# A change to a kernel

A Trainium2 kernel in raw Bass. Each change is traced through the code before it is run; then its result is given, and at the end why.

## The inputs

From the reference program:

~~~python
kernel_name = 'mk_macaron_d1_jaxref_r8_4f13b4'
~~~

The reference program's inputs, by name, type and shape:

~~~text
L0_attn_x: float32 [4, 1024, 128]
L0_attn_Wq: float32 [128, 128]
L0_attn_Wk: float32 [128, 128]
L0_attn_Wv: float32 [128, 128]
L0_attn_Wo: float32 [128, 128]
L0_attn_gamma: float32 [128]
L0_attn_beta: float32 [128]
L0_attn_Wg1: float32 [128, 8]
L0_attn_Wg2: float32 [8, 128]
L0_ffn_Wr: float32 [8, 128]
L0_ffn_br: float32 [8]
L0_ffn_W1: float32 [8, 512, 128]
L0_ffn_b1: float32 [8, 512]
L0_ffn_W2: float32 [8, 128, 512]
L0_ffn_b2: float32 [8, 128]
~~~

## The kernel

This version passes the check below. Parts that the changes do not touch are left out, as marked.

~~~python
from collections import namedtuple
from contextlib import ExitStack
import numpy as np
import concourse.bass as bass
from concourse import mybir
F32 = mybir.dt.float32
BF16 = mybir.dt.bfloat16
I32 = mybir.dt.int32
ALU = mybir.AluOpType
ACT = mybir.ActivationFunctionType
AX_X = mybir.AxisListType.X
P = 128
BATCH, SEQ, D = 4, 1024, 128
STEPS = SEQ // P
TOKEN_TILES = BATCH * STEPS
EXPERTS, FF = 8, 512
FB = FF // P
SPLIT = ((3, 5), (4, 4))
LAYERS, GROUPS = len(SPLIT), 2
# ... lines 20 to 31 left out
UNIT = list_units()
LAYER_TILES = UNIT[GROUPS].start
MAX_TILES = max(u.tiles for u in UNIT)
MAX_SLOTS = max(u.slots for u in UNIT)
# ... lines 36 to 44 stand in the diff
RING = 24
W1_BUFS = 4
LOAD_SEMS = 8
SCATTER_SEMS = 12
ROUND = 1.5 * 2.0 ** 23
RSQRT_MAGIC = float(0x5F3759DF + 0x00800000)
# ... lines 51 to 57 stand in the diff
    CONST[_name] = (_at, _width)
    _at += _width
CONST_W = _at
Step = namedtuple("Step", "n par")
BIAS_W = FF + D
def step(k):
    return Step(k, k % 2)
def wait(eng, sem, value):
    if value > 0:
        eng.wait_ge(sem, value)
class Chain:
    def __init__(self, eng, sem):
        self.eng, self.sem, self.k = eng, sem, 0
# ... lines 71 to 74 left out
def build(nc, x, w1t, bias, w2t, wrt, br, wqkv, wg1t, wg2, wo, gamma, beta, decay, const, out):
    with ExitStack() as ctx:
        def sb(name, shape, dt=F32):
            return ctx.enter_context(nc.sbuf_tensor(name, shape, dt))
        def pb(name, shape=(P, 512)):
            return ctx.enter_context(nc.psum_tensor(name, list(shape), F32))
        def sem(name):
            return ctx.enter_context(nc.semaphore(name))
# ... lines 83 to 99 left out
        decay_sb = sb("decay_sb", [P, HEADS * P])
# ... lines 101 to 103 left out
        wqkv_sb = sb("wqkv_sb", [P, 3 * D])
        wo_sb = sb("wo_sb", [P, D])
        wg_sb = sb("wg_sb", [P, D])
        gb_sb = sb("gb_sb", [P, 2])
        upper_bf = sb("upper_bf", [P, P], BF16)
        ones_bf = sb("ones_bf", [P, P], BF16)
# ... lines 110 to 123 stand in the diff
        o_gT = sb("o_gT", [P, BATCH * P])
        wg1_sb, wg2_sb = o_gT[0:HD, 0:D], o_gT[0:HD, D:2 * D]
        carry = sb("carry", [P, BATCH * D])
# ... lines 127 to 145 left out
        AHEAD, OUTPUT, ROUTED = 0, BATCH, 2 * BATCH
        LN_W = max(3 * BATCH, MAX_TILES)
        st = sb("st", [P, LN_W, 6])
        mean2, var, yy, tt, uu = (sb(n, [P, LN_W]) for n in ("mean2", "var", "yy", "tt", "uu"))
        rstd = [sb(f"rstd{i}", [P, LN_W]) for i in range(2)]
        shift = [sb(f"shift{i}", [P, LN_W]) for i in range(2)]
        bank = [pb(f"bank{i}") for i in range(8)]
        def cst(name, rows_=P):
            a, w = CONST[name]
            return const_sb[0:rows_, a:a + w]
        ident = cst("ident")
        per_batch = lambda ap, w=D: ap.rearrange("p (b d) -> p b d", b=BATCH)
        rows_v = rows[:, :].rearrange("p (t w) -> p t w", w=ROW)
        row_of = lambda t: rows[:, t * ROW:(t + 1) * ROW]
        x_of = lambda t: rows[:, t * ROW:t * ROW + D]
        n_of = lambda t: normed[:, t * D:(t + 1) * D]
        x_of_step = lambda s: rows_v[:, s * BATCH:(s + 1) * BATCH, 0:D]
        in_ring = lambda G, lo=0, hi=ROW: ring[:, G % RING * ROW + lo:G % RING * ROW + hi]
        ids_in_ring = lambda G: in_ring(G, ID_AT, ID_AT + 1).bitcast(I32)
        x_loaded = [sem(f"x_loaded{c}") for c in range(STEPS)]
        const_loaded, decay_loaded = sem("const_loaded"), sem("decay_loaded")
# ... lines 167 to 172 left out
        rnT_ready, rnT_copied, rows_kept = sem("rnT_ready"), sem("rnT_copied"), sem("rows_kept")
        logits_ready, logits_added = sem("logits_ready"), sem("logits_added")
        logits_added0 = [sem(f"logits_added0_{g}") for g in range(GROUPS)]
        ln_chain0 = [sem(f"ln_chain0_{g}") for g in range(GROUPS)]
# ... lines 177 to 180 left out
        slot_loaded = [sem(f"slot_loaded{r}") for r in range(LOAD_SEMS)]
        scattered = [sem(f"scattered{r}") for r in range(SCATTER_SEMS)]
        w1_loaded = [sem(f"w1_loaded{r}") for r in range(W1_BUFS)]
        xT_ready, xT_copied, b1_copied, slot_normed = sem("xT_ready"), sem("xT_copied"), sem("b1_copied"), sem("slot_normed")
        up_a, up_b, relu_a, relu_b = sem("up_a"), sem("up_b"), sem("relu_a"), sem("relu_b")
# ... lines 186 to 202 stand in the diff
        EARLY_SCATTERS = 6
        ROUTE_TURN = SPLIT[1][0] - 1 + 3
        xT_bank, bank_a, bank_b, y_bank = bank[0], bank[1], bank[2], bank[6]
        counts_bank = bank[5]
        router_bank = [bank[4], bank[7]]
        SMALL = 11
        wait_scattered = lambda eng, G: eng.wait_ge(scattered[G % SCATTER_SEMS], 16 * (G // SCATTER_SEMS + 1))
# ... lines 210 to 224 stand in the diff
            by_step = lambda ap: ap.rearrange("(b c p) d -> p c b d", b=BATCH, p=P)
            x_v, x1_v = by_step(x), by_step(x1)
            for c in range(STEPS):
                sp.dma_start(x_of_step(c), x_v[:, c]).then_inc(x_loaded[c], 16)
            def fill_slots(u):
                sp.dma_start(slots_in[u].rearrange("(p t) w -> p t w", p=P),
                             fill[:, :].unsqueeze(1).to_broadcast([P, UNIT[u].slots, ROW])).then_inc(slots_filled[u], 16)
# ... lines 232 to 283 left out
            for G in range(LAYERS * LAYER_TILES - SCATTER_SEMS, LAYERS * LAYER_TILES):
                wait_scattered(sp, G)
        @block.gpsimd
        def _(pool):
            pool.memset(fill[:, 0:ID_AT], 0.0).then_inc(fill_ready, 1)
            pool.memset(fill[:, ID_AT + 1:ROW], 0.0).then_inc(fill_ready, 1)
# ... lines 290 to 295 stand in the diff
                wait(pool, paused, k - 1)
                pool.memset(scratch[k % 2][:, :], 0.0).then_inc(paused, 1)
                pauses[0] += 1
            def sort_rows(u):
                unit = UNIT[u]
                pool.wait_ge(rows_kept, unit.layer * STEPS + (unit.first + unit.tiles) // BATCH)
# ... lines 302 to 311 left out
            def scatter(first, end):
                for G in range(first, end):
                    pool.wait_ge(y_done, G + 1)
                    if G >= SCATTER_SEMS:
                        wait_scattered(pool, G - SCATTER_SEMS)
                    pause()
                    pool.indirect_dma_start(
# ... lines 319 to 330 stand in the diff
                                   cst("carry_mask").unsqueeze(1).to_broadcast([P, BATCH, D]),
                                   ALU.mult).then_inc(delta_masked, 1)
# ... lines 333 to 355 stand in the diff
            scatter(LAYER_TILES + EARLY_SCATTERS, LAYERS * LAYER_TILES)
        @block.scalar
        def _(act):
# ... lines 359 to 362 left out
            nc.scalar.activation(gateT[0][:, 0:1], cst("decay_c"), ACT.Silu).then_inc(table_loaded, 1)
            def normalise(dst, src, par, col, done):
                for b in range(BATCH):
                    nc.scalar.activation(dst[:, b * D:(b + 1) * D], src(b), ACT.Identity,
                                         bias=shift[par][:, col + b:col + b + 1],
                                         scale=rstd[par][:, col + b:col + b + 1]).then_inc(done, 1)
# ... lines 369 to 372 left out
            def expert_pass(l, between):
# ... lines 374 to 385 left out
                def relu_first(G):
                    act.wait_ge(up_a, G + 1)
                    act.wait_ge(b1_copied, G + 1)
                    wait(act, down_done, G - 1)
                    for f in range(2):
                        last = nc.scalar.activation(hT_a[G % 2][:, f * P:(f + 1) * P], bank_a[:, f * P:(f + 1) * P], ACT.Relu,
                                                    bias=b1_cur[G % 2][:, f:f + 1])
                    last.then_inc(relu_a, 1)
                for G in range(base - 1, end):
                    if G - base in between:
                        between[G - base]()
                    if G + 1 < end:
                        copy_b1(G + 1)
# ... lines 399 to 420 stand in the diff
                nc.scalar.activation(gateT[s.par][:, :], bank[6][:, :], ACT.Tanh, scale=0.5).then_inc(gate_done, 1)
            def normalise_output(k):
                act.wait_ge(ln_ready, ln_turn(k) + 1)
                wait(act, onT_ready, k - 1)
                normalise(o_n, lambda b: o_all[:, b * D:(b + 1) * D], k % 2, OUTPUT, on_done)
# ... lines 426 to 432 stand in the diff
                for b in range(BATCH):
                    t, col = (k - 2) * BATCH + b, ROUTED + b
                    last = nc.scalar.activation(n_of(t), x_of(t), ACT.Identity,
                                                bias=shift[k % 2][:, col:col + 1], scale=rstd[k % 2][:, col:col + 1])
                tiles, cols = slice((k - 2) * BATCH, (k - 1) * BATCH), slice(ROUTED, ROUTED + BATCH)
                nc.scalar.activation(rows_v[:, tiles, SCALE_AT], rstd[k % 2][:, cols], ACT.Copy)
                nc.scalar.activation(rows_v[:, tiles, SHIFT_AT], shift[k % 2][:, cols], ACT.Copy).then_inc(rows_kept, 1)
# ... lines 440 to 472 stand in the diff
                    last = nc.scalar.activation(n_of(t), x_of(t), ACT.Identity, bias=shift[1][:, col:col + 1],
                                                scale=rstd[1][:, col:col + 1])
                last.then_inc(rows_kept, 1)
            act.wait_ge(table_loaded, 1)
            for r in range(SPLIT[0][0]):
                route_copy(r, r % 2, bank[r % 2])
            act.wait_ge(ln_chain0[1], SMALL + 2)
# ... lines 480 to 487 left out
            nc.scalar.activation(b1_t[:, :].rearrange("p (e f) -> p f e", f=FB),
                                 bank[7][:, D:D + EXPERTS * FB].rearrange("p (f e) -> p f e", f=FB),
                                 ACT.Copy).then_inc(wg_copied, 1)
            act.wait_ge(wg_copied, 1)
            expert_pass(0, {45: lambda: first_ahead(0)})
            first_ahead(1)
# ... lines 494 to 499 stand in the diff
                6: lambda: route_copy(STEPS + 6, 0, bank[4]), 9: lambda: normalise_routed(9),
                11: lambda: route_copy(STEPS + 7, 1, bank[4])})
        @block.vector
        def _(dve):
            def tile_stats(col, src, tiles=BATCH):
                for b in range(tiles):
                    last = nc.vector.bn_stats(st[:, col + b, :], src(b))
                return last
# ... lines 508 to 627 left out
            def expert_pass(l, between):
# ... lines 629 to 640 left out
                def relu_second(G):
# ... lines 642 to 644 left out
                    for f in range(2):
                        last = nc.vector.tensor_scalar(hT_b[G % 2][:, f * P:(f + 1) * P], bank_b[:, f * P:(f + 1) * P],
                                                       b1_cur[G % 2][:, 2 + f:3 + f], 0.0, ALU.add, ALU.max)
                    last.then_inc(relu_b, 1)
                def add_y(G):
                    dve.wait_ge(down_done, G + 1)
                    dve.wait_ge(biased, G + 1)
                    nc.vector.scalar_tensor_tensor(out=in_ring(G, 0, D), in0=y_bank[:, 0:D], scalar=0.5, in1=in_ring(G, 0, D),
                                                   op0=ALU.mult, op1=ALU.add).then_inc(y_done, 1)
                normalise_slot(base)
                for G in range(base - 1, end + 1):
# ... lines 656 to 659 left out
                    if G + 1 < end:
                        add_b2(G + 1)
                    if base <= G < end:
# ... lines 663 to 697 stand in the diff
                wait(dve, wo_ready, s.n)
                nc.vector.scalar_tensor_tensor(out=o_gT[:, :], in0=gateT[s.par][:, :], scalar=1.0, in1=o_nT[:, :],
                                               op0=ALU.add, op1=ALU.mult).then_inc(gated, 1)
            def residual(s):
                dve.wait_ge(wo_ready, s.n + 1)
                nc.vector.scalar_tensor_tensor(out=x_of_step(s.n), in0=per_batch(bank[7][:, :]), scalar=0.5, in1=x_of_step(s.n),
                                               op0=ALU.mult, op1=ALU.add).then_inc(res_done, 1)
            res_tile = lambda s: lambda b: x_of(s * BATCH + b)
            def first_stats():
                for c in range(2):
                    dve.wait_ge(x_loaded[c], 32)
                    last = tile_stats(c * BATCH, res_tile(c))
                last.then_inc(ln_chain, 1)
            def turn_small(k, first, end, lo, hi):
                for i in range(first, end):
                    small(i, lo, hi, k % 2, ln_chain, ln_turn(k) * (SMALL + 1), ln_ready)
            def output_stats(k):
                dve.wait_ge(o_done, k)
                return tile_stats(OUTPUT, lambda b: o_all[:, b * D:(b + 1) * D])
            def residual_stats(k):
                residual(step(k - 2))
                dve.wait_ge(res_done, k - 1)
                tile_stats(ROUTED, res_tile(k - 2)).then_inc(ln_chain, 1)
# ... lines 721 to 764 stand in the diff
            nc.vector.tensor_copy(ones_bf[:, :], cst("ones")).then_inc(bf_ready, 1)
            nc.vector.tensor_copy(rows_v[:, :, ID_AT].bitcast(I32), cst("token")).then_inc(ids_ready, 1)
            dve.wait_ge(router_loaded, 32)
# ... lines 768 to 774 left out
            dve.wait_ge(b2_loaded, 16)
            nc.vector.tensor_scalar(b2_sb[:, :], b2_sb[:, :], 0.5, None, ALU.mult).then_inc(b2_halved, 1)
# ... lines 777 to 782 stand in the diff
                    route(2)
            both = (OUTPUT, ROUTED + BATCH)
            expert_pass(1, {
                0: lambda: (output_stats(8), residual_stats(8), turn_small(8, 0, SMALL + 1, *both)),
                2: lambda: router_bias(5), 4: lambda: gate(step(7)), 5: lambda: residual_stats(9),
# ... lines 788 to 792 left out
        def _(pe):
            mm = nc.tensor.matmul
# ... lines 795 to 802 left out
            def transpose4(dst, src, done):
                for b in range(BATCH):
                    last = nc.tensor.transpose(dst[:, b * P:(b + 1) * P], src(b), ident)
                last.then_inc(done, 1)
# ... lines 807 to 817 left out
            def expert_pass(l, between):
# ... lines 819 to 828 left out
                def up(G):
                    pe.wait_ge(xT_copied, G + 1)
                    pe.wait_ge(w1_loaded[G % W1_BUFS], 16 * (G // W1_BUFS + 1))
                    for half, (to, before, done) in enumerate(((bank_a, relu_a, up_a), (bank_b, relu_b, up_b))):
                        wait(pe, before, G)
                        for f in range(2):
                            last = mm(to[:, f * P:(f + 1) * P], w1_ring[G % W1_BUFS][:, (2 * half + f) * P:(2 * half + f + 1) * P],
                                      slot_xT[G % 2][:, :], start=True, stop=True)
                        last.then_inc(done, 1)
                def down(G):
# ... lines 839 to 841 left out
                    for f in range(FB):
                        h = (hT_a, hT_b)[f // 2][G % 2]
                        last = mm(y_bank[:, 0:D], h[:, f % 2 * P:(f % 2 + 1) * P], w2_sb[:, bass.ds(expert[G] + f * D, D)],
                                  start=(f == 0), stop=(f == FB - 1))
                    last.then_inc(down_done, 1)
                for G in range(base - 1, end + 1):
# ... lines 848 to 852 left out
                    if G > base:
                        down(G - 1)
# ... lines 855 to 911 stand in the diff
                for b in range(BATCH):
                    last = mm(bank[7][:, b * D:(b + 1) * D], o_gT[:, b * P:(b + 1) * P], wo_sb[:, :], start=True, stop=True)
                last.then_inc(wo_ready, 1)
# ... lines 915 to 949 stand in the diff
            pe.wait_ge(router_loaded, 32)
            for g in range(GROUPS):
                for k in range(SPLIT[0][g] + 1):
                    r = UNIT[g].first // BATCH + k
                    if k < SPLIT[0][g]:
                        pe.wait_ge(rows_kept, r + 1)
                        wait(pe, rnT_copied, r - 1)
# ... lines 957 to 967 left out
            for f in range(FB):
                last = nc.tensor.transpose(bank[7][:, D + f * EXPERTS:D + (f + 1) * EXPERTS], b1_rows[:, f * P:(f + 1) * P],
                                           ident[0:EXPERTS, 0:EXPERTS])
            last.then_inc(wg_ready, 1)
            pe.wait_ge(wg_copied, 1)
            pe.wait_ge(w2_loaded, 16)
# ... lines 974 to 989 stand in the diff
                2: lambda: out_transpose(step(7)), 4: lambda: (out_product(step(7)), route_transpose(step(6))),
                5: lambda: route(6), 9: lambda: route_transpose(step(7)), 10: lambda: route(7),
                11: lambda: route_counts(3)})
def head_slopes():
    start = 2.0 ** (-2.0 ** (-(np.log2(HEADS) - 3)))
    s = np.array([start * start ** i for i in range(HEADS)], dtype=np.float32)
    return (s * np.float32(1.0 + 1e-05)).astype(np.float64)
def constants():
# ... lines 998 to 1000 left out
    per_row = np.repeat(s, HD)
    head = np.arange(P) // HD
    parts = {
        "ident": np.eye(P),
        "carry_mask": head[:, None] == head[None, :],
# ... lines 1006 to 1011 stand in the diff
        "prefer": np.tile((EXPERTS - np.arange(EXPERTS))[None, :], (P, 1)),
        "token": i[:, None] + P * (np.arange(STEPS)[:, None] + STEPS * np.arange(BATCH)[None, :]).reshape(1, -1),
        "slot_tile": np.tile(np.arange(MAX_SLOTS)[None, :], (P, 1)),
    }
    const = np.concatenate([np.asarray(parts[n], dtype=np.float64) for n in CONST], axis=1).astype(np.float32)
    return decay.transpose(1, 0, 2).reshape(P, HEADS * P).astype(np.float32), const
def kernel(**inputs):
# ... lines 1019 to 1022 left out
    w2 = a["L0_ffn_W2"].reshape(EXPERTS, D, FB, P)
# ... lines 1024 to 1046 left out
~~~

## The check

Each version is built for the chip and then run in the instruction-level simulator with its race detector on. The run must end, and the outputs must be finite and agree with the reference within bounds. A version can fail by a data race, a semaphore race, a deadlock, NaN or inf, wrong values, a read of memory that it has not written, or a refusal by the build. The simulator fills memory that was never written with NaN and refuses most reads of bytes that still belong to an earlier tile.

## Change 1, to the kernel above

~~~diff
--- before.py
+++ after.py
@@ -36,9 +36,9 @@
 NO_TOKEN = BATCH * SEQ
 HEADS = 16
 HD = D // HEADS
-PAIRS = HEADS // 2
-UH = HD * HD
-UW = HEADS * UH
+STRIPS, IN_STRIP = 4, 4
+SW = P // STRIPS
+VW = IN_STRIP * (SW + HD)
 EPS = 1e-5
 ROW = 144
 ID_AT, SCALE_AT, SHIFT_AT = D, D + 1, D + 2
@@ -51,7 +51,7 @@
 ROOT_3_8 = float(np.sqrt(3 / 8))
 CONST = {}
 _at = 0
-for _name, _width in (("ident", P), ("carry_mask", P), ("decay_q", P), ("decay_k", P), ("decay_c", 1),
+for _name, _width in (("ident", P), ("carry_mask", P), ("decay_q", P), ("decay_k", P), ("decay_c", 1), ("in_strip", IN_STRIP),
                       ("upper", P), ("ones", P),
                       *((f"not_first{n}", EXPERTS * n) for n in sorted({u.tiles for u in UNIT})),
                       ("prefer", EXPERTS), ("slot_tile", MAX_SLOTS), ("token", TOKEN_TILES)):
@@ -110,14 +110,16 @@
         xn = sb("xn", [P, BATCH * D])
         xnT = [sb(f"xnT{i}", [P, BATCH * P]) for i in range(2)]
         rnT = [sb(f"rnT{i}", [P, BATCH * P]) for i in range(2)]
-        qkv = [sb(f"qkv{i}", [P, BATCH * 3 * D]) for i in range(2)]
+        qT = sb("qT", [P, BATCH * P])
+        qz = [sb(f"qz{i}", [P, BATCH * IN_STRIP * P]) for i in range(2)]
+        kT = [sb(f"kT{i}", [P, BATCH * P]) for i in range(2)]
+        kk = [sb(f"kk{i}", [P, BATCH * D]) for i in range(2)]
+        vz = [sb(f"vz{i}", [P, BATCH * STRIPS * VW]) for i in range(2)]
+        pT = [sb(f"pT{i}", [P, HEADS * P]) for i in range(2)]
         gateT = [sb(f"gateT{i}", [P, BATCH * P]) for i in range(2)]
-        outer_all = sb("outer_all", [P, 2 * BATCH * UW])
-        outer = [outer_all[:, i * BATCH * UW:(i + 1) * BATCH * UW] for i in range(2)]
         kd = [sb(f"kd{i}", [P, BATCH * D]) for i in range(2)]
         qdT = [sb(f"qdT{i}", [P, BATCH * P]) for i in range(2)]
-        qS = [sb(f"qS{i}", [P, 512]) for i in range(3)]
-        o_in = sb("o_in", [P, BATCH * D])
+        oT = sb("oT", [P, BATCH * P])
         o_all = sb("o_all", [P, BATCH * D])
         o_n = sb("o_n", [P, BATCH * D])
         o_nT = sb("o_nT", [P, BATCH * P])
@@ -186,17 +188,18 @@
         down_done, biased, y_done = sem("down_done"), sem("biased"), sem("y_done")
         ln_chain, ln_ready, xn_done, xnT_ready, xnT_copied = (
             sem("ln_chain"), sem("ln_ready"), sem("xn_done"), sem("xnT_ready"), sem("xnT_copied"))
-        qkv_ready, qkv_done, gate_ready, gate_done = sem("qkv_ready"), sem("qkv_done"), sem("gate_ready"), sem("gate_done")
-        outer_done, kd_done, qT_ready, qdT_done = sem("outer_done"), sem("kd_done"), sem("qT_ready"), sem("qdT_done")
-        state_ready, qS_done, o_in_done = sem("state_ready"), sem("qS_done"), sem("o_in_done")
-        inter_ready, o_done, delta_ready, delta_copied, carry_done = (
-            sem("inter_ready"), sem("o_done"), sem("delta_ready"), sem("delta_copied"), sem("carry_done"))
+        q_ready, q_done, kT_ready, kT_done, kv_ready, kv_done = (
+            sem("q_ready"), sem("q_done"), sem("kT_ready"), sem("kT_done"), sem("kv_ready"), sem("kv_done"))
+        gate_ready, gate_done, kd_done, qdT_done = sem("gate_ready"), sem("gate_done"), sem("kd_done"), sem("qdT_done")
+        scores_ready, masked, o_part = sem("scores_ready"), sem("masked"), sem("o_part")
+        oT_copied, o_ready, o_done, delta_ready, delta_copied, carry_done = (
+            sem("oT_copied"), sem("o_ready"), sem("o_done"), sem("delta_ready"), sem("delta_copied"), sem("carry_done"))
         on_done, onT_ready, onT_copied, gated, wo_ready, res_done = (
             sem("on_done"), sem("onT_ready"), sem("onT_copied"), sem("gated"),
             sem("wo_ready"), sem("res_done"))
         b2_halved, carry_aged = sem("b2_halved"), sem("carry_aged")
         delta_masked = sem("delta_masked")
-        first_outer_done, table_loaded = sem("first_outer_done"), sem("table_loaded")
+        table_loaded, vz_ready, xn_scaled = sem("table_loaded"), sem("vz_ready"), sem("xn_scaled")
         WARM0, WARM1 = 3, 4
         TURNS = range(-1, STEPS)
         ln_turn = lambda k: max(k + 1, 0)
@@ -210,15 +213,12 @@
         layer_of = lambda G: G // LAYER_TILES
         unit_of = lambda G: max(u for u in range(UNITS) if UNIT[u].start <= G)
         first_of_unit = lambda G: UNIT[unit_of(G)].start == G
-        def outer_product(eng, n, half, b):
-            w = HEADS // 2
-            at = b * 3 * D + half * w * HD
-            k_ = qkv[n % 2][:, at + D:at + D + w * HD].unsqueeze(2).to_broadcast([P, w * HD, HD])
-            v_ = (qkv[n % 2][:, at + 2 * D:at + 2 * D + w * HD].rearrange("p (h e) -> p h e", e=HD)
-                  .unsqueeze(2).to_broadcast([P, w, HD, HD]))
-            u_ = outer[n % 2][:, b * UW + half * w * UH:b * UW + (half + 1) * w * UH]
-            return eng.tensor_tensor(u_.rearrange("p (h d e) -> p h d e", d=HD, e=HD),
-                                     k_.rearrange("p (h d) e -> p h d e", d=HD), v_, ALU.mult)
+        v_own = lambda s, b: (vz[s.par][:, b * STRIPS * VW:(b + 1) * STRIPS * VW]
+                              .rearrange("p (t r w) -> p t r w", t=STRIPS, r=IN_STRIP)[:, :, :, 0:HD])
+        def v_block(s, b, t, r):
+            at = (b * STRIPS + t) * VW + r * SW
+            return vz[s.par][:, at:at + SW]
+        nth = lambda s, b: BATCH * s.n + b
         block = ctx.enter_context(nc.Block())
         @block.sync
         def _(sp):
@@ -290,6 +290,8 @@
             pool.memset(fill[:, ID_AT:ID_AT + 1].bitcast(I32), NO_TOKEN).then_inc(fill_ready, 1)
             pool.memset(rows_v[:, :, SHIFT_AT + 1:ROW], 0.0).then_inc(fill_ready, 1)
             pool.memset(carry[:, :], 0.0).then_inc(carry_done, 1)
+            for z in vz:
+                pool.memset(z[:, :], 0.0).then_inc(vz_ready, 1)
             pauses = [0]
             def pause():
                 k = pauses[0]
@@ -319,12 +321,16 @@
                         x1 if layer_of(G) == 0 else out, bass.IndirectOffsetOnAxis(ap=ids_in_ring(G), axis=0),
                         in_ring(G, 0, D), None, bounds_check=NO_TOKEN - 1,
                         oob_is_err=False).then_inc(scattered[G % SCATTER_SEMS], 16)
-            def decay_keys(n):
-                pool.wait_ge(qkv_done, BATCH * (n + 1))
-                wait(pool, delta_ready, n - 1)
-                pool.tensor_tensor(per_batch(kd[n % 2][:, :]),
-                                   qkv[n % 2][:, :].rearrange("p (b w) -> p b w", b=BATCH)[:, :, D:2 * D],
+            def decay_keys(s):
+                pool.wait_ge(kv_done, 2 * (s.n + 1))
+                wait(pool, delta_ready, s.n - 1)
+                pool.tensor_tensor(per_batch(kd[s.par][:, :]), per_batch(kk[s.par][:, :]),
                                    cst("decay_k").unsqueeze(1).to_broadcast([P, BATCH, D]), ALU.mult).then_inc(kd_done, 1)
+            def decay_queries(s):
+                pool.wait_ge(q_done, s.n + 1)
+                wait(pool, o_part, STRIPS * BATCH * (s.n - 1))
+                pool.tensor_tensor(per_batch(qdT[s.par][:, :]), per_batch(qT[:, :]),
+                                   cst("decay_q").unsqueeze(1).to_broadcast([P, BATCH, P]), ALU.mult).then_inc(qdT_done, 1)
             def update_carry(n):
                 pool.wait_ge(delta_copied, n + 1)
                 pool.tensor_tensor(per_batch(carry_new[:, :]), per_batch(carry_new[:, :]),
@@ -333,23 +339,29 @@
                 pool.wait_ge(delta_masked, n + 1)
                 pool.wait_ge(carry_aged, n + 1)
                 pool.tensor_tensor(carry[:, :], carry[:, :], carry_new[:, :], ALU.add).then_inc(carry_done, 1)
-            def outer_products(n):
-                pool.wait_ge(qkv_done, BATCH * (n + 1))
-                wait(pool, state_ready, PAIRS * (n - 1))
-                for h in range(2):
-                    if n > 0 or h > 0:
-                        for b in range(BATCH):
-                            last = outer_product(pool, n, h, b)
-                        last.then_inc(outer_done, 1)
+            def normalise_ahead(k):
+                n = k + 2
+                pool.wait_ge(ln_ready, ln_turn(k) + 1)
+                pool.wait_ge(xnT_ready, n)
+                spread = lambda t: t[k % 2][:, AHEAD:AHEAD + BATCH].unsqueeze(2).to_broadcast([P, BATCH, D])
+                pool.tensor_tensor(per_batch(xn[:, :]), x_of_step(n), spread(rstd), ALU.mult).then_inc(xn_scaled, 1)
+                pool.wait_ge(xn_scaled, k + 1)
+                pool.tensor_tensor(per_batch(xn[:, :]), per_batch(xn[:, :]), spread(shift), ALU.add).then_inc(xn_done, 1)
+            def attention(k):
+                cur, nxt = step(k), step(k + 1)
+                has_cur, has_nxt = k >= 0, k + 1 < STEPS
+                if k >= 1:
+                    update_carry(k - 1)
+                if has_nxt:
+                    decay_queries(nxt)
+                    decay_keys(nxt)
+                if has_cur and k + 2 < STEPS:
+                    normalise_ahead(k)
             sort_rows(0)
             sort_rows(1)
             scatter(0, LAYER_TILES)
-            for n in range(STEPS):
-                outer_products(n)
-                if n + 1 < STEPS:
-                    decay_keys(n)
-                if n > 0:
-                    update_carry(n - 1)
+            for k in TURNS:
+                attention(k)
             sort_rows(2)
             scatter(LAYER_TILES, LAYER_TILES + EARLY_SCATTERS)
             sort_rows(3)
@@ -399,22 +411,42 @@
                         copy_xT(G + 1)
                     if G >= base:
                         relu_first(G)
-            def attn_front(s):
+            def copy_xn(s):
                 act.wait_ge(xnT_ready, s.n + 1)
                 wait(act, gate_ready, s.n - 1)
                 nc.scalar.activation(xnT[s.par][:, :], bank[5][:, :], ACT.Copy).then_inc(xnT_copied, 1)
-                if s.n >= 2:
-                    age_carry(s.n - 2)
-                wait(act, qS_done, PAIRS * (s.n - 1))
-                wait(act, outer_done, 2 * (s.n - 1) - 1)
-                if s.n == 2:
-                    act.wait_ge(first_outer_done, 1)
+            def queries(s):
+                act.wait_ge(q_ready, s.n + 1)
+                wait(act, qdT_done, s.n)
+                wait(act, scores_ready, STRIPS * BATCH * (s.n - 1))
+                nc.scalar.activation(qT[:, :], bank[4][:, :], ACT.Silu)
+                for r in range(IN_STRIP):
+                    to = qz[s.par][:, :].rearrange("p (b r i) -> p b r i", b=BATCH, r=IN_STRIP)[:, :, r, :]
+                    last = nc.scalar.activation(to, per_batch(bank[4][:, :]), ACT.Silu, scale=cst("in_strip")[:, r:r + 1])
+                last.then_inc(q_done, 1)
+            def keys(s):
+                act.wait_ge(kT_ready, s.n + 1)
+                nc.scalar.activation(kT[s.par][:, :], bank[5][:, :], ACT.Silu).then_inc(kT_done, 1)
+            def keys_values(s, half):
+                act.wait_ge(kv_ready, 2 * s.n + half + 1)
+                act.wait_ge(vz_ready, 2)
                 wait(act, kd_done, s.n - 1)
+                wait(act, o_part, STRIPS * BATCH * (s.n - 1))
                 wait(act, delta_ready, s.n - 1)
-                for b in range(BATCH):
-                    act.wait_ge(qkv_ready, BATCH * s.n + b + 1)
-                    nc.scalar.activation(qkv[s.par][:, b * 3 * D:(b + 1) * 3 * D], bank[3 + b % 2][:, 0:3 * D],
-                                         ACT.Silu).then_inc(qkv_done, 1)
+                from_ = bank[6][:, :].rearrange("p (b w) -> p b w", b=2)
+                nc.scalar.activation(per_batch(kk[s.par][:, :])[:, 2 * half:2 * half + 2], from_[:, :, 0:D], ACT.Silu)
+                for b in range(2):
+                    last = nc.scalar.activation(v_own(s, 2 * half + b), from_[:, b, D:2 * D].rearrange(
+                        "p (t r e) -> p t r e", t=STRIPS, r=IN_STRIP), ACT.Silu)
+                last.then_inc(kv_done, 1)
+            def copy_oT(s):
+                act.wait_ge(o_part, STRIPS * BATCH * (s.n + 1))
+                wait(act, o_ready, s.n)
+                nc.scalar.activation(oT[:, :], bank[7][:, :], ACT.Copy).then_inc(oT_copied, 1)
+            def copy_o(s):
+                act.wait_ge(o_ready, s.n + 1)
+                wait(act, on_done, BATCH * s.n)
+                nc.scalar.activation(o_all[:, :], bank[7][:, :], ACT.Copy).then_inc(o_done, 1)
             def gate_tanh(s):
                 act.wait_ge(gate_ready, s.n + 1)
                 wait(act, gated, s.n - 1)
@@ -426,7 +458,7 @@
             def output_copy(k):
                 act.wait_ge(onT_ready, k)
                 wait(act, gated, k - 1)
-                nc.scalar.activation(o_nT[:, :], bank[3][:, :], ACT.Identity, bias=gb_sb[:, 1:2],
+                nc.scalar.activation(o_nT[:, :], bank[5][:, :], ACT.Identity, bias=gb_sb[:, 1:2],
                                      scale=gb_sb[:, 0:1]).then_inc(onT_copied, 1)
             def normalise_routed(k):
                 act.wait_ge(ln_ready, ln_turn(k) + 1)
@@ -440,33 +472,39 @@
             def age_carry(k):
                 act.wait_ge(delta_ready, k + 1)
                 act.wait_ge(carry_done, k + 1)
-                act.wait_ge(inter_ready, k + 1)
                 nc.scalar.activation(carry[:, :], carry[:, :], ACT.Copy, scale=cst("decay_c")).then_inc(carry_aged, 1)
                 nc.scalar.activation(carry_new[:, :], bank[6][:, :], ACT.Copy).then_inc(delta_copied, 1)
-            def normalise_ahead(n, par, col):
-                wait(act, xnT_ready, n)
-                normalise(xn, lambda b: x_of(n * BATCH + b), par, col, xn_done)
             def first_ahead(n):
                 act.wait_ge(ln_ready, 1)
-                normalise_ahead(n, 0, n * BATCH)
+                wait(act, xnT_ready, n)
+                for b in range(BATCH):
+                    col = n * BATCH + b
+                    last = nc.scalar.activation(xn[:, b * D:(b + 1) * D], x_of(n * BATCH + b), ACT.Identity,
+                                                bias=shift[0][:, col:col + 1], scale=rstd[0][:, col:col + 1])
+                last.then_inc(xn_done, 1)
             def attention(k):
-                if k + 1 < STEPS:
-                    attn_front(step(k + 1))
-                else:
+                cur, nxt = step(k), step(k + 1)
+                has_cur, has_nxt = k >= 0, k + 1 < STEPS
+                if k >= 1:
                     age_carry(k - 1)
-                if 0 <= k - 3:
+                    copy_o(step(k - 1))
+                if has_nxt:
+                    copy_xn(nxt)
+                    queries(nxt)
+                    keys(nxt)
+                    keys_values(nxt, 0)
+                    keys_values(nxt, 1)
+                if k >= 3:
                     route_copy(STEPS + k - 3, step(k - 3).par, bank[4])
-                if k >= 0:
-                    gate_tanh(step(k))
-                    act.wait_ge(ln_ready, ln_turn(k) + 1)
-                if 0 <= k - 1:
+                if has_cur:
+                    gate_tanh(cur)
+                if k >= 1:
                     normalise_output(k)
-                if 0 <= k - 1:
                     output_copy(k)
-                if 0 <= k and k + 2 < STEPS:
-                    normalise_ahead(k + 2, k % 2, AHEAD)
-                if 0 <= k - 2:
+                if k >= 2:
                     normalise_routed(k)
+                if has_cur:
+                    copy_oT(cur)
             def normalise_step(r):
                 for b in range(BATCH):
                     t, col = r * BATCH + b, (r - SPLIT[0][0]) * BATCH + b
@@ -494,6 +532,7 @@
             act.wait_ge(attn_w_loaded, 16 * 6)
             for k in TURNS:
                 attention(k)
+            copy_o(step(7))
             expert_pass(1, {
                 1: lambda: route_copy(STEPS + 5, 1, bank[4]), 2: lambda: normalise_output(8),
                 3: lambda: output_copy(8), 4: lambda: normalise_routed(8),
@@ -663,35 +702,12 @@
                         relu_second(G)
                     if G > base:
                         add_y(G - 1)
-            def front(s):
-                dve.wait_ge(qT_ready, s.n + 1)
-                wait(dve, inter_ready, s.n - 1)
-                nc.vector.tensor_tensor(per_batch(qdT[s.par][:, :]), per_batch(bank[5][:, :]),
-                                        cst("decay_q").unsqueeze(1).to_broadcast([P, BATCH, P]),
-                                        ALU.mult).then_inc(qdT_done, 1)
-            def times_q(s, h):
-                q_ = qkv[s.par][:, :].rearrange("p (b w) -> p b w", b=BATCH)
-                wait(dve, o_in_done, PAIRS * s.n + h - 2)
-                dve.wait_ge(state_ready, PAIRS * s.n + h + 1)
-                q2 = q_[:, :, h * 2 * HD:(h + 1) * 2 * HD].unsqueeze(3).to_broadcast([P, BATCH, 2 * HD, HD])
-                nc.vector.tensor_tensor(qS[h % 3][:, :].rearrange("p (b a e) -> p b a e", b=BATCH, e=HD),
-                                        bank[h % 3][:, :].rearrange("p (b a e) -> p b a e", b=BATCH, e=HD),
-                                        q2, ALU.mult).then_inc(qS_done, 1)
-            def sum_d(s, h):
-                dve.wait_ge(qS_done, PAIRS * s.n + h + 1)
-                w = BATCH * 2 * HD
-                nc.vector.tensor_reduce(o_in[:, h * w:(h + 1) * w].rearrange("p (a e) -> p a e", e=HD),
-                                        qS[h % 3][:, :].rearrange("p (a d e) -> p a e d", d=HD, e=HD),
-                                        AX_X, ALU.add).then_inc(o_in_done, 1)
-            def join(s):
-                dve.wait_ge(inter_ready, s.n + 1)
-                dve.wait_ge(o_in_done, PAIRS * (s.n + 1))
-                wait(dve, on_done, BATCH * s.n)
-                w2 = 2 * HD
-                nc.vector.tensor_tensor(
-                    o_all[:, :].rearrange("p (b h w) -> p b h w", b=BATCH, w=w2),
-                    bank[7][:, :].rearrange("p (b h w) -> p b h w", b=BATCH, w=w2),
-                    o_in[:, :].rearrange("p (h b w) -> p b h w", b=BATCH, w=w2), ALU.add).then_inc(o_done, 1)
+            def mask(s, b, strip):
+                i = nth(s, b)
+                dve.wait_ge(scores_ready, STRIPS * (i + 1))
+                wait(dve, o_part, STRIPS * (i - 1))
+                at = slice(strip * IN_STRIP * P, (strip + 1) * IN_STRIP * P)
+                nc.vector.tensor_tensor(pT[i % 2][:, at], bank[strip][:, :], decay_sb[:, at], ALU.mult).then_inc(masked, 1)
             def gate(s):
                 dve.wait_ge(onT_copied, s.n + 1)
                 dve.wait_ge(gate_done, s.n + 1)
@@ -721,44 +737,37 @@
             def router_bias(s):
                 dve.wait_ge(logits_ready, STEPS + s + 1)
                 add_router_bias(s * BATCH * EXPERTS, bank[4], BATCH, logits_added)
-            def first_outer():
-                dve.wait_ge(qkv_done, BATCH)
-                for b in range(BATCH):
-                    last = outer_product(nc.vector, 0, 0, b)
-                last.then_inc(first_outer_done, 1)
             def attention(k):
                 here = step(k)
-                if k >= 0:
-                    cols = []
-                    if k + 2 < STEPS:
-                        dve.wait_ge(x_loaded[k + 2], 32)
-                        last = tile_stats(AHEAD, res_tile(k + 2))
-                        cols.append(AHEAD)
-                    if 0 <= k - 1:
-                        last = output_stats(k)
-                        cols.append(OUTPUT)
-                    times_q(here, 0)
-                    if 0 <= k - 2:
-                        residual_stats(k)
-                        cols.append(ROUTED)
-                    else:
-                        last.then_inc(ln_chain, 1)
-                    lo, hi = min(cols), max(cols) + BATCH
-                    for h in range(PAIRS):
-                        turn_small(k, 2 * h, min(2 * h + 1, SMALL + 1), lo, hi)
-                        if h + 1 < PAIRS:
-                            times_q(here, h + 1)
-                        turn_small(k, 2 * h + 1, min(2 * h + 2, SMALL + 1), lo, hi)
-                        sum_d(here, h)
-                if k == -1:
-                    first_outer()
-                if k + 1 < STEPS:
-                    front(step(k + 1))
-                if 0 <= k:
-                    join(here)
-                if 0 <= k - 1:
+                if k < 0:
+                    return
+                cols = []
+                for strip in range(STRIPS):
+                    mask(here, 0, strip)
+                if k + 2 < STEPS:
+                    dve.wait_ge(x_loaded[k + 2], 32)
+                    last = tile_stats(AHEAD, res_tile(k + 2))
+                    cols.append(AHEAD)
+                if k >= 1:
+                    last = output_stats(k)
+                    cols.append(OUTPUT)
+                for strip in range(STRIPS):
+                    mask(here, 1, strip)
+                if k >= 2:
+                    residual_stats(k)
+                    cols.append(ROUTED)
+                else:
+                    last.then_inc(ln_chain, 1)
+                lo, hi = min(cols), max(cols) + BATCH
+                turn_small(k, 0, 2, lo, hi)
+                for b in range(2, BATCH):
+                    for strip in range(STRIPS):
+                        mask(here, b, strip)
+                        i = 2 + 5 * (b - 2) + 2 * strip
+                        turn_small(k, i, min(i + 2, SMALL + 1, 7 + 5 * (b - 2)), lo, hi)
+                if k >= 1:
                     gate(step(k - 1))
-                if 0 <= k - 3:
+                if k >= 3:
                     router_bias(k - 3)
             dve.wait_ge(const_loaded, 16)
             nc.vector.tensor_copy(upper_bf[:, :], cst("upper"))
@@ -777,6 +786,7 @@
             dve.wait_ge(b2_halved, 1)
             chain_at = lambda first, end: lambda: turn_small(-2, first, end, 0, 2 * BATCH)
             expert_pass(0, {41: first_stats, 42: chain_at(0, 3), 43: chain_at(3, 6), 44: chain_at(6, 9), 45: chain_at(9, SMALL + 1)})
+            dve.wait_ge(decay_loaded, 16)
             for k in TURNS:
                 attention(k)
                 if k == ROUTE_TURN:
@@ -855,57 +865,71 @@
                     if G - base in between:
                         between[G - base]()
             def norm_transpose(s):
-                pe.wait_ge(xn_done, BATCH * (s.n + 1))
-                wait(pe, qdT_done, s.n)
+                pe.wait_ge(xn_done, s.n + 1)
+                wait(pe, onT_copied, s.n - 2)
                 transpose4(bank[5], lambda b: xn[:, b * D:(b + 1) * D], xnT_ready)
-            def project(s, b):
+            def query_product(s):
                 pe.wait_ge(xnT_copied, s.n + 1)
-                wait(pe, qkv_done, BATCH * s.n + b - 1)
-                if b == 0:
-                    wait(pe, onT_copied, s.n - 2)
-                if b == 1:
-                    wait(pe, logits_added, s.n - 4)
-                mm(bank[3 + b % 2][:, 0:3 * D], xnT[s.par][:, b * P:(b + 1) * P], wqkv_sb[:, :],
-                   start=True, stop=True).then_inc(qkv_ready, 1)
+                wait(pe, logits_added, s.n - 4)
+                mm(bank[4][:, :], wqkv_sb[:, 0:D], xnT[s.par][:, :], start=True, stop=True).then_inc(q_ready, 1)
+            def key_product(s):
+                pe.wait_ge(xnT_copied, s.n + 1)
+                mm(bank[5][:, :], wqkv_sb[:, D:2 * D], xnT[s.par][:, :], start=True, stop=True).then_inc(kT_ready, 1)
+            def key_value_product(s, half):
+                pe.wait_ge(xnT_copied, s.n + 1)
+                wait(pe, kv_done, 2 * s.n + half)
+                if half == 0:
+                    wait(pe, delta_copied, s.n - 1)
+                for b in range(2):
+                    at = (2 * half + b) * P
+                    last = mm(bank[6][:, b * 2 * D:(b + 1) * 2 * D], xnT[s.par][:, at:at + P], wqkv_sb[:, D:3 * D],
+                              start=True, stop=True)
+                last.then_inc(kv_ready, 1)
             def gate_product(s):
-                if s.n == 0:
-                    pe.wait_ge(y_done, LAYER_TILES)
+                pe.wait_ge(kv_done, 2 * min(s.n + 2, STEPS))
                 wait(pe, delta_copied, s.n)
                 mm(bank[6][:, :], wg_sb[:, :], xnT[s.par][:, :], start=True, stop=True).then_inc(gate_ready, 1)
-            def state_product(s, h):
-                if s.n == 0 and h == 0:
-                    pe.wait_ge(first_outer_done, 1)
-                if s.n > 0 or h >= PAIRS // 2:
-                    pe.wait_ge(outer_done, 2 * s.n + h // (PAIRS // 2))
-                before = PAIRS * s.n + h - 3 if h >= 3 else PAIRS * (s.n - 1) + 6 + h if h < 2 else PAIRS * (s.n - 1) + 5
-                wait(pe, qS_done, before + 1)
-                for a in range(2):
-                    u = outer[s.par][:, :].rearrange("p (b w) -> p b w", b=BATCH)[:, :, (2 * h + a) * UH:(2 * h + a + 1) * UH]
-                    to = bank[h % 3][:, :].rearrange("p (b a w) -> p b a w", b=BATCH, a=2)[:, :, a, :]
-                    last = mm(to, decay_sb[:, (2 * h + a) * P:(2 * h + a + 1) * P], u, start=True, stop=True)
-                last.then_inc(state_ready, 1)
-            def inter_product(s):
-                pe.wait_ge(qdT_done, s.n + 1)
-                pe.wait_ge(carry_done, s.n + 1)
-                wait(pe, res_done, s.n - 1)
-                for b in range(BATCH):
-                    last = mm(bank[7][:, b * D:(b + 1) * D], qdT[s.par][:, b * P:(b + 1) * P], carry[:, b * D:(b + 1) * D],
-                              start=True, stop=True)
-                last.then_inc(inter_ready, 1)
+            def score_products(s, b):
+                i = nth(s, b)
+                if b == 0:
+                    pe.wait_ge(q_done, s.n + 1)
+                    pe.wait_ge(kT_done, s.n + 1)
+                wait(pe, masked, STRIPS * i)
+                for t in range(STRIPS):
+                    rows_ = slice(t * SW, (t + 1) * SW)
+                    mm(bank[t][:, :], kT[s.par][rows_, b * P:(b + 1) * P],
+                       qz[s.par][rows_, b * IN_STRIP * P:(b + 1) * IN_STRIP * P], start=True, stop=True).then_inc(scores_ready, 1)
+            def output_products(s, b):
+                i = nth(s, b)
+                if b == 0:
+                    pe.wait_ge(carry_done, s.n + 1)
+                    pe.wait_ge(qdT_done, s.n + 1)
+                    pe.wait_ge(kv_done, 2 * (s.n + 1))
+                    wait(pe, o_done, s.n)
+                    wait(pe, res_done, s.n - 1)
+                pe.wait_ge(masked, STRIPS * (i + 1))
+                cols = slice(b * P, (b + 1) * P)
+                mm(bank[7][:, cols], carry[:, cols], qdT[s.par][:, cols], start=True, stop=False)
+                for r in range(IN_STRIP):
+                    for t in range(STRIPS):
+                        h = IN_STRIP * t + r
+                        last = mm(bank[7][t * SW:(t + 1) * SW, cols], v_block(s, b, t, r),
+                                  pT[i % 2][:, h * P:(h + 1) * P], start=False, stop=(r == IN_STRIP - 1))
+                        if r == IN_STRIP - 1:
+                            last.then_inc(o_part, 1)
+            def output_transpose(s):
+                pe.wait_ge(oT_copied, s.n + 1)
+                transpose4(bank[7], lambda b: oT[:, b * P:(b + 1) * P], o_ready)
             def carry_product(s):
                 pe.wait_ge(kd_done, s.n + 1)
                 pe.wait_ge(gate_done, s.n + 1)
                 for b in range(BATCH):
-                    v_ = qkv[s.par][:, b * 3 * D + 2 * D:(b + 1) * 3 * D]
-                    last = mm(bank[6][:, b * D:(b + 1) * D], kd[s.par][:, b * D:(b + 1) * D], v_, start=True, stop=True)
+                    last = mm(bank[6][:, b * D:(b + 1) * D], kd[s.par][:, b * D:(b + 1) * D], v_own(s, b), start=True, stop=True)
                 last.then_inc(delta_ready, 1)
-            def q_transpose(s):
-                pe.wait_ge(qkv_done, BATCH * (s.n + 1))
-                transpose4(bank[5], lambda b: qkv[s.par][:, b * 3 * D:b * 3 * D + D], qT_ready)
             def out_transpose(s):
                 pe.wait_ge(on_done, BATCH * (s.n + 1))
-                wait(pe, onT_copied, s.n)
-                transpose4(bank[3], lambda b: o_n[:, b * D:(b + 1) * D], onT_ready)
+                pe.wait_ge(kT_done, min(s.n + 3, STEPS))
+                transpose4(bank[5], lambda b: o_n[:, b * D:(b + 1) * D], onT_ready)
             def out_product(s):
                 pe.wait_ge(gated, s.n + 1)
                 pe.wait_ge(o_done, min(s.n + 2, STEPS))
@@ -915,35 +939,47 @@
             def route_transpose(s):
                 pe.wait_ge(rows_kept, STEPS + s.n + 1)
                 wait(pe, logits_added, s.n)
+                pe.wait_ge(q_done, min(s.n + 5, STEPS))
                 transpose4(bank[4], lambda b: n_of(s.n * BATCH + b), rnT_ready)
             def attention(k):
                 cur, nxt = step(k), step(k + 1)
-                has_cur, has_nxt = 0 <= k < STEPS, 0 <= k + 1 < STEPS
-                for h in range(PAIRS):
-                    if has_cur:
-                        state_product(cur, h)
-                    if h == 0 and 0 <= k - 2 < STEPS:
-                        out_product(step(k - 2))
-                    if has_nxt:
-                        if h == 0 and k >= 0:
-                            norm_transpose(nxt)
-                        if 1 <= h <= BATCH:
-                            project(nxt, h - 1)
-                        if h == BATCH + 2:
-                            q_transpose(nxt)
-                    if has_cur and h == BATCH + 1:
-                        gate_product(cur)
-                    if 0 <= k - 3 and h == BATCH + 2:
-                        route_transpose(step(k - 3))
+                has_cur, has_nxt = k >= 0, k + 1 < STEPS
                 if has_cur:
-                    inter_product(cur)
-                    if k + 1 < STEPS:
-                        carry_product(cur)
-                if 0 <= k - 1 < STEPS:
-                    out_transpose(step(k - 1))
-                if 0 <= k - 3:
+                    score_products(cur, 0)
+                if k >= 1:
+                    output_transpose(step(k - 1))
+                if has_nxt and k >= 0:
+                    norm_transpose(nxt)
+                if has_cur:
+                    score_products(cur, 1)
+                if has_nxt:
+                    query_product(nxt)
+                    key_product(nxt)
+                if k >= 2:
+                    out_product(step(k - 2))
+                if has_nxt:
+                    key_value_product(nxt, 0)
+                if has_cur:
+                    output_products(cur, 0)
+                    score_products(cur, 2)
+                if has_nxt:
+                    key_value_product(nxt, 1)
+                if k >= 3:
+                    route_transpose(step(k - 3))
+                if has_cur:
+                    output_products(cur, 1)
+                    score_products(cur, 3)
+                    gate_product(cur)
+                    output_products(cur, 2)
+                if k >= 3:
                     s = step(k - 3)
                     route_product(STEPS + s.n, s.par, bank[4], 0)
+                if has_cur:
+                    if has_nxt:
+                        carry_product(cur)
+                    output_products(cur, 3)
+                if k >= 1:
+                    out_transpose(step(k - 1))
             pe.wait_ge(const_loaded, 16)
             keep_warm(WARM0)
             keep_warm_by_columns(WARM1)
@@ -974,16 +1010,16 @@
             pe.wait_ge(rows_sorted[0], 16 * UNIT[0].tiles)
             keep_warm_by_columns(WARM1)
             expert_pass(0, {46: lambda: norm_transpose(step(0))})
-            pe.wait_ge(decay_loaded, 16)
             for k in TURNS:
                 attention(k)
                 if k == ROUTE_TURN:
-                    pe.wait_ge(qdT_done, k + 2)
+                    pe.wait_ge(onT_copied, k)
                     route_counts(2)
                     pe.wait_ge(counts_read[2], 1)
+            output_transpose(step(7))
             out_product(step(6))
             route_transpose(step(5))
-            pe.wait_ge(qS_done, STEPS * PAIRS)
+            pe.wait_ge(masked, STRIPS * BATCH * STEPS)
             route = lambda s: route_product(STEPS + s, s % 2, bank[4], 0)
             expert_pass(1, {
                 0: lambda: route(5),
@@ -1006,6 +1042,7 @@
         "decay_q": np.exp(-per_row[:, None] * (i[None, :] + 1)),
         "decay_k": np.exp(-per_row[None, :] * (P - 1 - i[:, None])),
         "decay_c": np.exp(-per_row[:, None] * P),
+        "in_strip": head[:, None] % IN_STRIP == np.arange(IN_STRIP)[None, :],
         "upper": diff > 0,
         "ones": np.ones((P, P)),
         **{f"not_first{n}": np.tile((np.arange(EXPERTS * n) % n != 0)[None, :], (P, 1)) for n in {u.tiles for u in UNIT}},
~~~

### Trace

1. Inventory, in diff order.
 - Constants: UH/UW go; STRIPS=4, IN_STRIP=4, SW=32, VW=160 come. `in_strip` joins CONST.
 - Buffers: qkv, outer_all, qS, o_in go; qT, qz, kT, kk, vz, pT, oT come.
 - Semaphores: qkv_*, outer_*, state_ready, inter_ready and others go; q_*, kT_*, kv_*, scores_ready, masked, o_part, oT_copied, o_ready, vz_ready, xn_scaled come.
 - Helpers: outer_product goes; v_own, v_block, nth come.
 - Pool: vz memsets, decay_queries, normalise_ahead, new attention order.
 - ACT: attn_front splits into copy_xn, queries, keys, keys_values; copy_oT and copy_o come; output_copy reads bank[5].
 - DVE: times_q, sum_d, join, front go; mask comes; decay_loaded wait moves here.
 - PE: project, state, inter and q_transpose go; query, key, key_value, score, output products and output_transpose come. `pe.wait_ge(y_done, LAYER_TILES)` goes from gate_product.
 - Pass edges: output_transpose(step(7)), copy_o(step(7)), wait on masked 128.

2. Is vz laid out correctly? A strip is 160 wide and v_own takes 8 of each 40: 0, 40, 80, 120. v_block takes 32 from r*32, so head r sits at offset r*8: for r=3, block 96..128 holds 120..128. The gaps are zeros from Pool's memset, and `act.wait_ge(vz_ready, 2)` precedes the ACT writes. Closed.

3. Score operands. qz copy r is Silu(scale*x) with scale 0 or 1, and Silu(0)=0, so other heads vanish. kT rows 32t..32t+31 hold heads 4t..4t+3. Column r*128+i of bank[t] is head 4t+r, matching decay_sb at h*P. Row tiles t write separate banks 0..3, so no two different row tiles access one bank at the same time, which the Trainium skill's PSUM page rules out. mask has one PSUM input and one SBUF input, legal on DVE.

4. Accumulation in bank[7]. `start=True, stop=False` on 128 partitions clears the bank's bits and sets those of cols b; the sixteen 32-partition matmuls then add. Earlier b are complete, so clearing their bits loses no data. The column tiles share a bank on disjoint quadrants, which the PSUM page allows. o_part rises 4 per b, 16 per step, matching every wait. Closed.

5. pT and score reuse, middle trip s=3, b=1, i=13: PE waits masked 52, the mask count through i=12. DVE waits scores_ready 56 and o_part 48, which is output through i=11, the last reader of pT[1]. Closed.

6. Bank[7] at k=4: output_transpose(3) waits oT_copied 4; out_product(2) waits o_done 4 and copy_o(3) supplies it; output_products(4,0) waits o_done 4 and res_done 3. Residual(2) on DVE precedes the b=2 masks, while output_products(4,0) needs only the b=0 masks, so no cycle forms here.

7. Carry ageing loses `inter_ready`. Readers of carry are output_products(k-1); ACT's copy_oT(k-1) waited for all 16*k o_part before age_carry(k-1). PE's carry_done k+1 counts the memset plus updates 0..k-1. Closed.

8. xn_done drops from four increments per step to one: first_ahead gives 1 each for n=0,1, normalise_ahead(k) gives 1 for n=k+2, and norm_transpose waits s.n+1. xnT_ready k+2 covers norm_transpose(k+1) before Pool rewrites xn. Closed.

9. Banks 4 and 5. query_product(nxt) follows score_products(cur,0), which waited q_done and kT_done for cur. norm_transpose(k+1) waits onT_copied k-1. route_transpose(k-3) waits q_done min(k+2,8); out_transpose(k-1) waits kT_done min(k+2,8). route_counts(2) at k=6 waits onT_copied 6, out_transpose(5)'s reader. Closed.

10. Bank[6] in the steady state, k=2: key_value_product(3,0) waits kv_done 6 and delta_copied 2. The delta of step 1 is copied in age_carry(1) on ACT. gate_product(2) waits kv_done 8; carry_product(2) waits gate_done 3. Closed inside the turns.

11. Bank[6] on the first trip. y_bank is bank[6], and the last DVE read of it in layer 0 is add_y(LAYER_TILES-1): `in0=y_bank[:, 0:D]` followed by `.then_inc(y_done, 1)`. The old first attention writer of bank[6] was gate_product(step 0), guarded by `pe.wait_ge(y_done, LAYER_TILES)`. Now attention(-1) has has_nxt true and runs query_product(0), key_product(0), key_value_product(0,0). The last writes bank[6][:, 0:256], covering columns 0..127 of y_bank on all partitions. Is it ordered after that add_y?

12. Its waits: `pe.wait_ge(xnT_copied, 1)`; `wait(pe, kv_done, 0)` is skipped because the value is 0; `wait(pe, delta_copied, -1)` is skipped too. Earlier in PE order come down(end-1), the producer add_y itself waits for, and then the attention loop. A wait for y_done = LAYER_TILES before down(end-1) would be a cycle, so the left-out lines ahead of it cannot hold one; after it the printed code has none.

13. Could xnT_copied 1 imply it? ACT's copy_xn(0) waits xnT_ready 1, raised by norm_transpose(0) at offset 46 of the pass. Before it ACT runs expert_pass(0), first_ahead(1) with ln_ready 1 and xnT_ready, and attn_w_loaded 96. ln_ready 1 comes from DVE's turn_small at offset 45, before the last add_y. relu_first waits up_a, b1_copied and down_done, none of which follows the last add_y. attn_w_loaded counts DMA loads; its issue lines are left out, but those weights are held to feed the earlier gate-weight work. No printed chain passes through add_y(LAYER_TILES-1).

14. So PE's write and DVE's read of bank[6], all quadrants, are unordered. The PSUM page names that pairing a collision, which hardware does not arbitrate. On the clock, first_ahead(1) and copy_xn may delay the PE past the read, but delay is not an order. ACT's keys_values comes later still and cannot help.

15. Remaining edges. Banks 0..3 at score_products(0,0): relu_a and relu_b were needed by earlier downs, and down data needs the hT writes. The masked 128 wait frees banks 0..3 before pass 1. turn_small pieces run 0-2, 2-4, 4-6, 6-7, 7-9, 9-11, 11-12, all twelve. SBUF grows by 3072 floats, 12 KiB per partition, plus a 16-byte constant; the total cannot be formed because allocations are left out.

16. Ranking: the missing y_done order before the first key_value_product is structural on every schedule and met at the start of attention. An SBUF refusal is only possible. No deadlock or wrong index appeared. The forecast is a data race on bank[6] between the last add_y of layer 0 and key_value_product(step 0).

Verdict before the run: it fails with a data race (chance of passing: 21 in 100).

### Result

The version failed with a data race.

~~~text
PsumBankConflict: PSUM bank conflict (core 0): PE WRITE(bank6) and the earlier DVE READ(bank6) both use PSUM bank 6, partitions 0-31, and nothing orders them: the earlier instruction is DVE instruction #384 and engine PE is only synchronized with DVE instructions through #383.
Prior Instruction I-6709 : DVE TensorScalarPtr wait:S[biased]>=46 out=[dt.float32@ring_set+3024:[[3456, 128], [1, 128]]] in=[dt.float32@bank6_set:[[512, 128], [1, 128]], 0.5, dt.float32@ring_set+3024:[[3456, 128], [1, 128]]] op0=AluOpType.mult reverse0=False op1=AluOpType.add reverse1=False apply_transpose=False is_tensor_scalar_addr=False is_scalar_tensor_tensor=True is_tensor_tensor_scan=False negate_second_output=False  update:S[y_done]++1
Current Instruction I-11222 :  PE Matmult wait:S[xnT_copied]>=1 out=[dt.float32@bank6_set:[[512, 128], [1, 256]]] in=[dt.float32@wqkv_sb_set+128:[[384, 128], [1, 256]], dt.float32@xnT0_set:[[512, 128], [1, 128]]] start_tensor_calc=True stop_tensor_calc=True tile_size=(128, 128) tile_position=(0, 0) 
~~~

## Trying a fix

Steps 11, 12 and 14 found this fault. DVE instruction #384, waiting `biased` 46, is the last `add_y` of layer 0; I-11222, waiting `xnT_copied` 1, is `key_value_product(step(0), 0)`. The repair supplies the dropped `y_done` wait at this new first attention writer of bank 6.

~~~diff
--- before.py
+++ after.py
@@ -880,4 +880,6 @@
                 wait(pe, kv_done, 2 * s.n + half)
                 if half == 0:
+                    if s.n == 0:
+                        pe.wait_ge(y_done, LAYER_TILES)
                     wait(pe, delta_copied, s.n - 1)
                 for b in range(2):
~~~

The wait counts every layer 0 `add_y`, including the read in the message, before PE overwrites bank 6. It cannot close a cycle: `down(end-1)` is already issued, and DVE finishes the pass without waiting for attention. Layer 1 increments of `y_done` follow later PE work. The remaining risk is a second hazard that this early stop hid, in the turns or at the entry to pass 1; the printed counts show none. Chance of passing: 79 in 100.

The patched version passed the check.

The run confirms that this one wait orders the bank 6 read, and the check met no second fault; the patched version was not run on a chip. The patch cures the fault, and `query_product` and `key_product` of step 0 still stand ahead of the wait. It gives up no part of the change, and the printed code shows no other place to mend.

## Why change 1 failed

The Trainium skill's PSUM page says that a TensorE write at the same time as a VectorE read in one bank and quadrant raises `PSUM_COLLISION` and is not arbitrated, so a chip is exposed too. Whether the two accesses would overlap in time there is not run. Before the change the first attention write of bank 6 was `gate_product` of step 0, behind `pe.wait_ge(y_done, LAYER_TILES)`.

The trace in hindsight. The forecast was right, by the real cause. Steps 11 to 14 decided it. Step 11 is false in one detail: "The last writes bank[6][:, 0:256]". `key_value_product(0,0)` loops `for b in range(2)` and writes columns 0 to 511; only its first matmul, the one in the message, stops at 255. Step 6 is loose where it says that `output_products(4,0)` "needs only the b=0 masks": its `res_done` 3 comes from `residual` of step 2, which DVE runs after the b=1 masks. `score_products(cur, 1)` stands earlier in PE order, so there is still no cycle. Step 13 guessed what the attention weights are for, since the loading lines are left out. The patched version settles the doubt of step 15: the SBUF growth, recounted as 3072 floats, fits.

To carry over. When a change gives a PSUM bank a new earliest writer in a phase, that writer must be ordered after the last access of the phase before on another engine, where the two share a quadrant. If no other wait orders it, put the wait that protected the old earliest writer ahead of the new one. Check calls of the `wait` helper whose value is zero or negative on the first step, since they emit nothing.
